# A change to a kernel

A Trainium2 kernel in Tile. Each change is traced through the code before it is run; then its result is given, and at the end why.

## The inputs

From the reference program:

~~~python
kernel_name = 'mk_seq_preln_d1_jaxref_r2_0b256b'
~~~

The reference program's inputs, by name, type and shape:

~~~text
L0_attn_x: float32 [8, 2048, 512]
L0_attn_A_log: float32 [512, 16]
L0_attn_D: float32 [512]
L0_attn_x_proj_w: float32 [96, 512]
L0_attn_dt_proj_w: float32 [512, 64]
L0_attn_dt_proj_b: float32 [512]
L0_ffn_weight_q: int8 [512, 512]
L0_ffn_weight_scale: float32 [512]
L0_ffn_bias: float32 [512]
~~~

## The kernel

This version passes the check below.

~~~python
from contextlib import ExitStack
import concourse.bass as bass
import concourse.tile as tile
from concourse import mybir
from concourse.bass import ds, ts
from concourse.masks import make_identity
from concourse._compat import with_exitstack
F32 = mybir.dt.float32
BF16 = mybir.dt.bfloat16
I8 = mybir.dt.int8
I32 = mybir.dt.int32
AF = mybir.ActivationFunctionType
ALU = mybir.AluOpType
AX = mybir.AxisListType
P = 128
T = 512
LN_EPS = 1e-05
Q_EPS = 1e-06
ROUND = 12582912.0
DIAG_STATES = [1, 4, 9, 13]
PREP_AT = dict(
    stats=(-19, -17, -15, -13),
    aggregate=(-18, -16, -14, -12),
    rstd=-11,
    norm=(5, 6, 7, 8),
    xnt_pe=(10, 12, 14, 16),
    xnt_act=(11, 13, 15, 17),
    xp_pe=(18, 19, 20, 22),
    xp_act=23,
    bt_pe=24,
    bt_act=25,
    dt_pe=(27, 29, 31, 33),
    softplus=(28, 30, 32, 34),
    dlt_pe=(36, 38, 40, 42),
    du=(37, 39, 41, 43),
)
POST_AT = dict(
    load=(0, 6),
    residual=(8, 10, 12, 13),
    stats=(15, 18, 20, 22),
    aggregate=(16, 19, 21, 23),
    rstd=23,
    norm=(29, 31, 33, 34),
    amax=(33, 36),
    scales=37,
    inverses=41,
    add_bias=(39, 43),
    rnd=(46, 47, 48, 49),
    q_pe=(50, 53, 59, 65),
    q_act=(52, 55, 61, 67),
    o_pe=(56, 62, 68, 71),
    o_out=(58, 64, 70, 73),
    add_x1=(65, 74),
    store=(71, 80),
)
LATE_AT = dict(
    load=(0, 6),
    residual=(8, 10, 12, 13),
    stats=(15, 18, 20, 22),
    aggregate=(16, 19, 21, 23),
    rstd=23,
    norm=(25, 27, 29, 30),
    amax=(28, 31),
    scales=33,
    inverses=36,
    add_bias=(35, 39),
    rnd=(37, 38, 39, 40),
    q_pe=(38, 41, 47, 53),
    q_act=(40, 43, 49, 55),
    o_pe=(44, 50, 56, 59),
    o_out=(46, 52, 58, 61),
    add_x1=(53, 61),
    store=(60, 66),
)
SKIP_AT = (45, 47, 49, 51)
EXP_NONE = (28, 29, 30, 31, 32, 33, 34)
EXP_TWO = (23, 25, 35, 36, 37, 39, 41)
@with_exitstack
def kernel_body(
    ctx: ExitStack,
    tc: tile.TileContext,
    x: bass.AP,
    a_log: bass.AP,
    d_skip: bass.AP,
    xproj_t: bass.AP,
    dtproj_t: bass.AP,
    dt_b: bass.AP,
    wq_t: bass.AP,
    w_scale: bass.AP,
    bias: bass.AP,
    out: bass.AP,
):
    nc = tc.nc
    B, L, DM = x.shape
    N = a_log.shape[1]
    R = dtproj_t.shape[0]
    E = xproj_t.shape[1]
    OUT = w_scale.shape[0]
    ND = DM // P
    NT = T // P
    G = 4
    NG = N // G
    NPAIR = N // 2
    CPB = L // T
    NCHUNK = B * CPB
    assert OUT == T == DM
    xf = x.flatten_outer_dims().rearrange("(k c p) d -> k p c d", p=P, c=NT)
    of = out.flatten_outer_dims()
    const = ctx.enter_context(tc.tile_pool(name="const", bufs=1))
    xpool = ctx.enter_context(tc.tile_pool(name="xp", bufs=3))
    chan = ctx.enter_context(tc.tile_pool(name="chan", bufs=2))
    bcp = ctx.enter_context(tc.tile_pool(name="bc", bufs=3))
    work = ctx.enter_context(tc.tile_pool(name="work", bufs=2))
    small = ctx.enter_context(tc.tile_pool(name="small", bufs=6))
    dram = ctx.enter_context(tc.tile_pool(name="dram", bufs=2, space=bass.MemoryType.DRAM))
    diagd = ctx.enter_context(tc.tile_pool(name="diagd", bufs=1, space=bass.MemoryType.DRAM))
    ps_y = ctx.enter_context(tc.tile_pool(name="ps_y", bufs=1, space=bass.MemoryType.PSUM))
    ps_b = ctx.enter_context(tc.tile_pool(name="ps_b", bufs=3, space=bass.MemoryType.PSUM))
    ps_m = ctx.enter_context(tc.tile_pool(name="ps_m", bufs=1, space=bass.MemoryType.PSUM))
    pin = tc.keep_in_program_order
    xn = {}
    def load_x(k):
        t = xpool.tile([P, NT, DM], F32, tag="x", name=f"x_{k}")
        pin(nc.sync.dma_start(out=t, in_=xf[k]))
        xn[k] = t
    x_0 = xpool.tile([P, NT, DM], F32, tag="x", name="x_0")
    for i in range(NT):
        pin(nc.sync.dma_start(out=x_0[:, i, :], in_=xf[0][:, i, :]))
    xn[0] = x_0
    ident = const.tile([P, P], F32, name="ident")
    make_identity(nc, ident)
    alog_sb = const.tile([P, ND, N], F32, name="alog_sb")
    pin(nc.scalar.dma_start(out=alog_sb, in_=a_log.rearrange("(c p) n -> p c n", p=P)))
    xproj_sb = const.tile([P, ND, E], F32, name="xproj_sb")
    pin(nc.scalar.dma_start(out=xproj_sb, in_=xproj_t.rearrange("(c p) e -> p c e", p=P)))
    dtproj_sb = const.tile([P, DM], F32, name="dtproj_sb")
    pin(nc.gpsimd.memset(dtproj_sb, 0.0))
    pin(nc.scalar.dma_start(out=dtproj_sb[:R], in_=dtproj_t))
    xp = const.tile([P, T], F32, name="xp")
    pin(nc.gpsimd.memset(xp, 0.0))
    dtb_sb = const.tile([P, ND], F32, name="dtb_sb")
    pin(nc.scalar.dma_start(out=dtb_sb, in_=dt_b.rearrange("(c p) -> p c", p=P)))
    dsk_sb = const.tile([P, ND], F32, name="dsk_sb")
    pin(nc.scalar.dma_start(out=dsk_sb, in_=d_skip.rearrange("(c p) -> p c", p=P)))
    if NCHUNK > 1:
        load_x(1)
    wq_i32 = work.tile([P, ND, OUT // 4], I32, tag="hc", bufs=3, name="wq_i32")
    pin(nc.sync.dma_start(out=wq_i32, in_=wq_t.rearrange("(c p) o -> p c o", p=P)))
    nhalf = const.tile([P, NT], F32, name="nhalf")
    pin(nc.gpsimd.memset(nhalf, -0.5))
    zeros = work.tile([P, T], F32, tag="hc", bufs=3, name="zeros")
    pin(nc.vector.memset(zeros, 0.0))
    a_exp = const.tile([P, ND, N], F32, name="a_exp")
    pin(nc.scalar.activation(a_exp, alog_sb, AF.Exp))
    warm = small.tile([P, NT], F32, tag="warm", bufs=1, name="warm")
    pin(nc.scalar.activation(warm, nhalf, AF.Softplus))
    a_neg = const.tile([P, ND, N], F32, name="a_neg")
    diag_d = const.tile([P, ND, P], F32, name="diag_d")
    wq_sb = const.tile([P, ND, OUT], BF16, name="wq_sb")
    ws_b = const.tile([P, OUT], F32, name="ws_b")
    bias_b = const.tile([P, OUT], F32, name="bias_b")
    state = [const.tile([P, ND], F32, name=f"state_{n}") for n in range(N)]
    DIAG = DIAG_STATES
    dg_dram = [diagd.tile([len(DIAG), P, NT, P], F32, name=f"dg_{j}") for j in range(2)]
    def is_diag(k, n):
        return n in DIAG or (k == 0 and n == 0)
    def zero_diagonals(j):
        for i in range(len(DIAG)):
            pin(nc.sync.dma_start(out=dg_dram[j][i], in_=zeros.rearrange("p (i t) -> p i t", t=P)))
    def late_constants():
        pin(nc.vector.tensor_scalar(a_neg, a_exp, -1.0, None, ALU.mult))
    def gpsimd_constants():
        for d in range(ND):
            pin(
                nc.gpsimd.tensor_scalar(
                    diag_d[:, d, :], ident, dsk_sb[:, d : d + 1], None, ALU.mult
                )
            )
        pin(nc.gpsimd.tensor_copy(wq_sb, wq_i32.bitcast(I8)))
    SLOTS = N * ND
    xn_t, delta, b_t = {}, {}, {}
    cts, bcs = {}, {}
    sts = {}
    mvs, nmrs, rstds, x1, zs, qts = {}, {}, {}, {}, {}, {}
    das, pbs, bts, hs, hcs, ys = {}, {}, {}, {}, {}, {}
    def stats(key, i, n, src):
        if i == 0:
            mvs[key] = small.tile([P, n, 2], F32, tag=f"mv{n}", name=f"mv_{key}")
        st = small.tile([P, 6], F32, tag="st", name=f"st_{key}_{i}")
        pin(nc.vector.bn_stats(st, src))
        sts[key, i] = st
    def aggregate(key, i):
        pin(nc.vector.bn_aggr(mvs[key][:, i, :], sts.pop((key, i))))
    def rstd_of(key, n):
        ve = small.tile([P, n], F32, tag="ve", name=f"ve_{key}")
        pin(nc.gpsimd.tensor_scalar(ve, mvs[key][:, :, 1], LN_EPS, None, ALU.add))
        rstd = small.tile([P, n], F32, tag="rstd", name=f"rstd_{key}")
        pin(nc.gpsimd.tensor_tensor(rstd, ve, nhalf[:, :n], ALU.pow))
        nm = small.tile([P, n], F32, tag="nm", name=f"nm_{key}")
        pin(nc.gpsimd.tensor_scalar(nm, mvs.pop(key)[:, :, 0], -1.0, None, ALU.mult))
        nmr = small.tile([P, n], F32, tag="nmr", name=f"nmr_{key}")
        pin(nc.gpsimd.tensor_tensor(nmr, nm, rstd, ALU.mult))
        nmrs[key], rstds[key] = nmr, rstd
    def store_diagonals(k):
        dg = dg_dram[k % 2]
        for j, n in enumerate(DIAG):
            pin(
                nc.sync.dma_start(
                    out=bass.AP(
                        tensor=dg.tensor,
                        offset=dg.offset + j * P * NT * P,
                        ap=[[NT * P + 1, P], [P, NT]],
                    ),
                    in_=b_t[k][:, :, n],
                )
            )
    def misc(name):
        return ps_m.tile([P, T], F32, tag="ps", name=name)
    def prep(k):
        key = f"a{k}"
        st = {}
        def norm(i):
            pin(
                nc.scalar.activation(
                    xn[k][:, i, :],
                    xn[k][:, i, :],
                    AF.Identity,
                    bias=nmrs[key][:, i : i + 1],
                    scale=rstds[key][:, i : i + 1],
                )
            )
        def xnt_pe(d):
            pt = misc(f"pxn_{k}_{d}")
            for i in range(NT):
                pin(nc.tensor.transpose(pt[:, ts(i, P)], xn[k][:, i, ts(d, P)], ident))
            st["pt", d] = pt
        def xnt_act(d):
            if d == 0:
                xn_t[k] = chan.tile([P, ND, T], F32, tag="xnT", name=f"xnT_{k}")
            pin(nc.scalar.copy(xn_t[k][:, d, :], st.pop(("pt", d))))
        def xp_pe(d):
            if d == 0:
                st["pp"] = misc(f"pxp_{k}")
            pin(
                nc.tensor.matmul(
                    st["pp"][:E],
                    lhsT=xproj_sb[:, d, :],
                    rhs=xn_t[k][:, d, :],
                    start=(d == 0),
                    stop=(d == ND - 1),
                )
            )
        def xp_act():
            pin(nc.scalar.copy(xp[:E], st.pop("pp")[:E]))
            bc = dram.tile([N, T], F32, tag="bc", name=f"bc_{k}")
            pin(nc.sync.dma_start(out=bc, in_=xp[R + N : E]))
            bcs[k] = bc
        def bt_pe():
            pt = misc(f"pbt_{k}")
            for i in range(NT):
                pin(
                    nc.tensor.transpose(
                        pt[:, ds(i * E, E)], xp[:E, ts(i, P)], ident[:E, :E]
                    )
                )
            st["pbt"] = pt
        def bt_act():
            t = chan.tile([P, NT, N], F32, tag="BT", name=f"BT_{k}")
            pin(
                nc.scalar.copy(
                    t, st.pop("pbt")[:, : NT * E].rearrange("p (i e) -> p i e", e=E)[:, :, R : R + N]
                )
            )
            b_t[k] = t
            store_diagonals(k)
        def dt_pe(d):
            pd = misc(f"pdt_{k}_{d}")
            pin(
                nc.tensor.matmul(
                    pd, lhsT=dtproj_sb[:, ts(d, P)], rhs=xp, start=True, stop=True
                )
            )
            st["pd", d] = pd
        def softplus(d):
            if d == 0:
                delta[k] = chan.tile([P, ND, T], F32, tag="delta", name=f"delta_{k}")
            pin(
                nc.scalar.activation(
                    delta[k][:, d, :], st.pop(("pd", d)), AF.Softplus, bias=dtb_sb[:, d : d + 1]
                )
            )
        def dlt_pe(i):
            pt = misc(f"pdl_{k}_{i}")
            for d in range(ND):
                pin(nc.tensor.transpose(pt[:, ts(d, P)], delta[k][:, d, ts(i, P)], ident))
            st["pdl", i] = pt
        def du(i):
            t = xn[k][:, i, :]
            pin(nc.vector.tensor_tensor(t, st.pop(("pdl", i)), t, ALU.mult))
        at = PREP_AT
        each = dict(
            stats=lambda i: stats(key, i, NT, xn[k][:, i, :]),
            aggregate=lambda i: aggregate(key, i),
            norm=norm,
            xnt_pe=xnt_pe,
            xnt_act=xnt_act,
            xp_pe=xp_pe,
            dt_pe=dt_pe,
            softplus=softplus,
            dlt_pe=dlt_pe,
            du=du,
        )
        once = dict(rstd=lambda: rstd_of(key, NT), xp_act=xp_act, bt_pe=bt_pe, bt_act=bt_act)
        steps = []
        for name, step in each.items():
            for i, slot in enumerate(at[name]):
                steps.append((slot, lambda step=step, i=i: step(i)))
        for name, step in once.items():
            steps.append((at[name], step))
        return sorted(steps, key=lambda at: at[0])
    def prep_first(second):
        x = xn[0]
        mv = small.tile([P, NT, 2], F32, tag=f"mv{NT}", name="mv_0")
        ve = small.tile([P, NT], F32, tag="ve", name="ve_0")
        rstd = small.tile([P, NT], F32, tag="rstd", name="rstd_0")
        nmr = small.tile([P, NT], F32, tag="nmr", name="nmr_0")
        xnt = chan.tile([P, ND, T], F32, tag="xnT", name="xnT_0")
        xn_t[0] = xnt
        dl = chan.tile([P, ND, T], F32, tag="delta", name="delta_0")
        delta[0] = dl
        bt = chan.tile([P, NT, N], F32, tag="BT", name="BT_0")
        b_t[0] = bt
        pts, pps = {}, {}
        def measure(i):
            st = small.tile([P, 6], F32, tag="st", name=f"st_0_{i}")
            pin(nc.vector.bn_stats(st, x[:, i, :]))
            pin(nc.vector.bn_aggr(mv[:, i, :], st))
            one = slice(i, i + 1)
            pin(nc.vector.tensor_scalar(ve[:, one], mv[:, i, 1:2], LN_EPS, None, ALU.add))
            pin(nc.gpsimd.tensor_tensor(rstd[:, one], ve[:, one], nhalf[:, one], ALU.pow))
        def norm(i):
            one = slice(i, i + 1)
            pin(
                nc.vector.tensor_scalar(
                    nmr[:, one], mv[:, i, 0:1], -1.0, rstd[:, one], ALU.mult, ALU.mult
                )
            )
            pin(
                nc.scalar.activation(
                    x[:, i, :], x[:, i, :], AF.Identity, bias=nmr[:, one], scale=rstd[:, one]
                )
            )
        def turn(i):
            pt = ps_b.tile([P, T], F32, tag="b", name=f"pxn_0_{i}")
            for d in range(ND):
                pin(nc.tensor.transpose(pt[:, ts(d, P)], x[:, i, ts(d, P)], ident))
            pts[i] = pt
        def turned(i):
            pin(
                nc.scalar.copy(
                    xnt[:, :, ts(i, P)], pts.pop(i).rearrange("p (d t) -> p d t", t=P)
                )
            )
        def project(i):
            pp = misc(f"pxp_0_{i}")
            for d in range(ND):
                pin(
                    nc.tensor.matmul(
                        pp[:E, :P],
                        lhsT=xproj_sb[:, d, :],
                        rhs=xnt[:, d, ts(i, P)],
                        start=(d == 0),
                        stop=(d == ND - 1),
                    )
                )
            pin(nc.vector.tensor_copy(xp[:E, ts(i, P)], pp[:E, :P]))
        def dt(i):
            for d in range(ND):
                if i == 0:
                    pps[d] = ps_y.tile([P, T], F32, tag=f"y{d}", name=f"pdt_0_{d}")
                pin(
                    nc.tensor.matmul(
                        pps[d][:, ts(i, P)],
                        lhsT=dtproj_sb[:, ts(d, P)],
                        rhs=xp[:, ts(i, P)],
                        start=True,
                        stop=True,
                    )
                )
        pw = misc("pwarm")
        for _ in range(9):
            pin(nc.tensor.matmul(pw[:, :P], lhsT=ident, rhs=ident, start=True, stop=True))
        measure(0)
        measure(1)
        norm(0)
        turn(0)
        measure(2)
        norm(1)
        turn(1)
        turned(0)
        measure(3)
        norm(2)
        turn(2)
        turned(1)
        late_constants()
        norm(3)
        project(0)
        turn(3)
        turned(2)
        turned(3)
        project(1)
        dt(0)
        project(2)
        dt(1)
        project(3)
        dt(2)
        bc = dram.tile([N, T], F32, tag="bc", name="bc_0")
        pin(nc.sync.dma_start(out=bc, in_=xp[R + N : E]))
        bcs[0] = bc
        for step in second[:4]:
            step()
        dt(3)
        pbt = ps_b.tile([P, T], F32, tag="b", name="pbt_0")
        for i in range(NT):
            pin(nc.tensor.transpose(pbt[:, ds(i * E, E)], xp[:E, ts(i, P)], ident[:E, :E]))
        pin(
            nc.vector.tensor_copy(
                bt, pbt[:, : NT * E].rearrange("p (i e) -> p i e", e=E)[:, :, R : R + N]
            )
        )
        load_c(0)
        for s in range(2):
            bts[s] = work.tile([P, NT, P], F32, tag="dg", bufs=2, name=f"dg_0_{s}")
            for i in range(NT):
                pin(
                    nc.gpsimd.tensor_scalar(
                        bts[s][:, i, :], ident, bt[:, i, s : s + 1], None, ALU.mult
                    )
                )
        for d in range(ND):
            pin(
                nc.scalar.activation(
                    dl[:, d, :], pps[d], AF.Softplus, bias=dtb_sb[:, d : d + 1]
                )
            )
            pt = ps_b.tile([P, T], F32, tag="b", name=f"pdl_0_{d}")
            for i in range(NT):
                pin(nc.tensor.transpose(pt[:, ts(i, P)], dl[:, d, ts(i, P)], ident))
            t = x[:, :, ts(d, P)]
            pin(nc.vector.tensor_tensor(t, pt.rearrange("p (i d) -> p i d", d=P), t, ALU.mult))
            if d in (1, 2):
                b_pe(d - 1)
        for step in second[4:]:
            step()
        gpsimd_constants()
        zero_diagonals(0)
        store_diagonals(0)
        pin(nc.sync.dma_start(out=ws_b, in_=w_scale.partition_broadcast(P)))
        pin(nc.sync.dma_start(out=bias_b, in_=bias.partition_broadcast(P)))
        zero_diagonals(1)
    def post(k):
        key = f"f{k}"
        st = {}
        def load(j):
            t = work.tile([P, 2, DM], F32, tag="x1", bufs=3, name=f"x1_{k}_{j}")
            pin(nc.sync.dma_start(out=t, in_=xf[k][:, ds(2 * j, 2), :]))
            x1[k, j] = t
        def x1_of(i):
            return x1[k, i // 2][:, i % 2, :]
        def residual(i):
            pin(nc.vector.tensor_tensor(x1_of(i), ys.pop((k, i)), x1_of(i), ALU.add))
        def norm(i):
            if i == 0:
                zs[k] = work.tile([P, NT, DM], F32, tag="z", bufs=1, name=f"z_{k}")
            pin(
                nc.scalar.activation(
                    zs[k][:, i, :],
                    x1_of(i),
                    AF.Identity,
                    bias=nmrs[key][:, i : i + 1],
                    scale=rstds[key][:, i : i + 1],
                )
            )
        def add_bias(j):
            t = x1[k, j]
            b = bias_b.unsqueeze(1).to_broadcast([P, 2, OUT])
            pin(nc.gpsimd.tensor_tensor(t, t, b, ALU.add))
        def amax(j):
            if j == 0:
                st["am"] = small.tile([P, NT], F32, tag="am", name=f"am_{k}")
            two = slice(2 * j, 2 * j + 2)
            pin(
                nc.vector.tensor_reduce(
                    st["am"][:, two], zs[k][:, two, :], AX.X, ALU.max, apply_absolute_value=True
                )
            )
        def scales():
            xs = small.tile([P, NT], F32, tag="xs", name=f"xs_{k}")
            pin(nc.gpsimd.tensor_scalar(xs, st["am"], Q_EPS, 1.0 / 127.0, ALU.max, ALU.mult))
            st["xs"] = xs
        def inverses():
            rs = small.tile([P, NT], F32, tag="rs", name=f"rs_{k}")
            pin(nc.vector.reciprocal(rs, st["xs"]))
            st["rs"] = rs
        def rnd(i):
            z = zs[k][:, i, :]
            pin(nc.scalar.activation(z, z, AF.Copy, bias=ROUND, scale=st["rs"][:, i : i + 1]))
        def q_pe(i):
            pz = misc(f"pz_{k}_{i}")
            for d in range(ND):
                pin(nc.tensor.transpose(pz[:, ts(d, P)], zs[k][:, i, ts(d, P)], ident))
            st["pz", i] = pz
        def q_act(i):
            qt = work.tile([P, ND, P], BF16, tag="qT", name=f"qT_{k}_{i}")
            pin(
                nc.scalar.activation(
                    qt, st.pop(("pz", i)).rearrange("p (d t) -> p d t", t=P), AF.Copy, bias=-ROUND
                )
            )
            qts[i] = qt
        def o_pe(i):
            po = misc(f"po_{k}_{i}")
            qt = qts.pop(i)
            for d in range(ND):
                pin(
                    nc.tensor.matmul(
                        po, lhsT=qt[:, d, :], rhs=wq_sb[:, d, :], start=(d == 0), stop=(d == ND - 1)
                    )
                )
            st["po", i] = po
        def o_out(i):
            pin(
                nc.vector.scalar_tensor_tensor(
                    zs[k][:, i, :],
                    st.pop(("po", i)),
                    st["xs"][:, i : i + 1],
                    ws_b,
                    ALU.mult,
                    ALU.mult,
                )
            )
        def add_x1(j):
            o = zs[k][:, ds(2 * j, 2), :]
            pin(nc.gpsimd.tensor_tensor(o, o, x1.pop((k, j)), ALU.add))
        def store(j):
            pin(
                nc.sync.dma_start(
                    out=of[ds(k * T + 2 * j * P, 2 * P), :].rearrange("(c p) d -> p c d", p=P),
                    in_=zs[k][:, ds(2 * j, 2), :],
                )
            )
        at = POST_AT if k < NCHUNK - 2 else LATE_AT
        each = dict(
            residual=residual,
            stats=lambda i: stats(key, i, NT, x1_of(i)),
            aggregate=lambda i: aggregate(key, i),
            norm=norm,
            rnd=rnd,
            q_pe=q_pe,
            q_act=q_act,
            o_pe=o_pe,
            o_out=o_out,
        )
        pair = dict(load=load, amax=amax, add_bias=add_bias, add_x1=add_x1, store=store)
        once = dict(rstd=lambda: rstd_of(key, NT), scales=scales, inverses=inverses)
        steps = []
        for name, step in (each | pair).items():
            for i, slot in enumerate(at[name]):
                steps.append((slot, lambda step=step, i=i: step(i)))
        for name, step in once.items():
            steps.append((at[name], step))
        return sorted(steps, key=lambda at: at[0])
    LAST = NCHUNK * N
    def exp_unit(u):
        s, d = divmod(u, ND)
        if s >= LAST:
            return
        k, n = divmod(s, N)
        t = work.tile([P, T], F32, tag="da", bufs=10, name=f"da_{k}_{n}_{d}")
        pin(nc.scalar.activation(t, delta[k][:, d, :], AF.Exp, scale=a_neg[:, d, n : n + 1]))
        das[u] = t
    def bt_piece(s, i):
        if s >= LAST:
            return
        k, n = divmod(s, N)
        if is_diag(k, n):
            if i == 0:
                bts[s] = work.tile([P, NT, P], F32, tag="dg", bufs=2, name=f"dg_{k}_{n}")
                pin(nc.sync.dma_start(out=bts[s], in_=dg_dram[k % 2][DIAG.index(n)]))
            return
        if i == 0:
            bts[s] = work.tile([P, NT, DM], F32, tag="bT", bufs=3, name=f"bT_{k}_{n}")
        pin(
            nc.scalar.activation(
                bts[s][:, i, :], xn[k][:, i, :], AF.Copy, scale=b_t[k][:, i, n : n + 1]
            )
        )
    def b_pe(u):
        s, d = divmod(u, ND)
        if s >= LAST:
            return
        k, n = divmod(s, N)
        pb = ps_b.tile([P, T], F32, tag="b", name=f"pb_{k}_{n}_{d}")
        for i in range(NT):
            if is_diag(k, n):
                pin(
                    nc.tensor.matmul(
                        pb[:, ts(i, P)],
                        lhsT=xn[k][:, i, ts(d, P)],
                        rhs=bts[s][:, i, :],
                        start=True,
                        stop=True,
                    )
                )
            else:
                pin(nc.tensor.transpose(pb[:, ts(i, P)], bts[s][:, i, ts(d, P)], ident))
        pbs[u] = pb
    def scan(u):
        s, d = divmod(u, ND)
        k, n = divmod(s, N)
        if d == 0:
            hs[s] = work.tile([P, ND, T], F32, tag="h", bufs=3, name=f"h_{k}_{n}")
        pin(
            nc.vector.tensor_tensor_scan(
                hs[s][:, d, :],
                das.pop(u),
                pbs.pop(u),
                0.0 if k % CPB == 0 else state[n][:, d : d + 1],
                ALU.mult,
                ALU.add,
            )
        )
    def load_c(s):
        if s >= LAST:
            return
        k, n = divmod(s, N)
        t = bcp.tile([P, 2, T], F32, tag="c", name=f"c_{k}_{n}")
        pin(nc.sync.dma_start(out=t, in_=bcs[k][ds(n, 2), :].partition_broadcast(P)))
        cts[s // 2] = t
    def c_mult(s):
        if s < 0 or s >= LAST - 1:
            return
        k, n = divmod(s, N)
        h = hs.pop(s)
        if k % CPB != CPB - 1:
            pin(nc.gpsimd.tensor_copy(state[n], h[:, :, T - 1]))
        hc = work.tile([P, ND, T], F32, tag="hc", bufs=3, name=f"hc_{k}_{n}")
        c = cts[s // 2][:, n % 2, :]
        pin(nc.gpsimd.tensor_tensor(hc, h, c.unsqueeze(1).to_broadcast([P, ND, T]), ALU.mult))
        hcs[s] = hc
    def y_pe(s, i):
        if s < 0 or s >= LAST - 1:
            return
        k, n = divmod(s, N)
        if n == 0:
            y = ps_y.tile([P, DM], F32, tag=f"y{i}", name=f"y_{k}_{i}")
            ys[k, i] = y
        y = ys[k, i]
        for d in range(ND):
            pin(
                nc.tensor.matmul(
                    y[:, ts(d, P)],
                    lhsT=hcs[s][:, d, ts(i, P)],
                    rhs=ident,
                    is_transpose=True,
                    start=(n == 0 and d == 0),
                    stop=(n == N - 1 and d == ND - 1),
                    skip_group_check=True,
                )
            )
    def skip_pe(k, i):
        for d in range(ND):
            pin(
                nc.tensor.matmul(
                    ys[k, i][:, ts(d, P)],
                    lhsT=xn_t[k][:, d, ts(i, P)],
                    rhs=diag_d[:, d, :],
                    start=False,
                    stop=False,
                    skip_group_check=True,
                )
            )
    def finish():
        k, s = NCHUNK - 1, LAST - 1
        h = hs.pop(s)
        hc = work.tile([P, ND, T], F32, tag="hc", bufs=3, name=f"hc_{k}_{N - 1}")
        c = cts[s // 2][:, (N - 1) % 2, :]
        for d in range(ND):
            pin(nc.vector.tensor_tensor(hc[:, d, :], h[:, d, :], c, ALU.mult))
            for i in range(NT):
                pin(
                    nc.tensor.matmul(
                        ys[k, i][:, ts(d, P)],
                        lhsT=hc[:, d, ts(i, P)],
                        rhs=ident,
                        is_transpose=True,
                        start=False,
                        stop=(d == ND - 1),
                        skip_group_check=True,
                    )
                )
        mv = small.tile([P, NT, 2], F32, tag=f"mv{NT}", name="mv_last")
        am = small.tile([P, NT], F32, tag="am", name="am_last")
        xs = small.tile([P, NT], F32, tag="xs", name="xs_last")
        rs = small.tile([P, NT], F32, tag="rs", name="rs_last")
        ve = small.tile([P, NT], F32, tag="ve", name="ve_last")
        rstd = small.tile([P, NT], F32, tag="rstd", name="rstd_last")
        nmr = small.tile([P, NT], F32, tag="nmr", name="nmr_last")
        z_all = work.tile([P, NT, DM], F32, tag="z", bufs=1, name="z_last")
        def x1_of(i):
            return x1[k, i // 2][:, i % 2, :]
        def measure(i):
            one = slice(i, i + 1)
            t = x1_of(i)
            pin(nc.vector.tensor_tensor(t, ys.pop((k, i)), t, ALU.add))
            st = small.tile([P, 6], F32, tag="st", name=f"st_last_{i}")
            pin(nc.vector.bn_stats(st, t))
            pin(nc.vector.bn_aggr(mv[:, i, :], st))
            pin(nc.vector.tensor_scalar(ve[:, one], mv[:, i, 1:2], LN_EPS, None, ALU.add))
            pin(nc.gpsimd.tensor_tensor(rstd[:, one], ve[:, one], nhalf[:, one], ALU.pow))
        def norm(i):
            one = slice(i, i + 1)
            pin(
                nc.vector.tensor_scalar(
                    nmr[:, one], mv[:, i, 0:1], -1.0, rstd[:, one], ALU.mult, ALU.mult
                )
            )
            pin(
                nc.scalar.activation(
                    z_all[:, i, :], x1_of(i), AF.Identity, bias=nmr[:, one], scale=rstd[:, one]
                )
            )
        def quantise(i):
            one = slice(i, i + 1)
            z = z_all[:, i, :]
            pin(
                nc.vector.tensor_reduce(
                    am[:, one], z, AX.X, ALU.max, apply_absolute_value=True
                )
            )
            pin(
                nc.vector.tensor_scalar(
                    xs[:, one], am[:, one], Q_EPS, 1.0 / 127.0, ALU.max, ALU.mult
                )
            )
            pin(nc.vector.reciprocal(rs[:, one], xs[:, one]))
            pin(nc.scalar.activation(z, z, AF.Copy, bias=ROUND, scale=rs[:, one]))
            pin(nc.gpsimd.tensor_tensor(x1_of(i), x1_of(i), bias_b, ALU.add))
            pz = ps_b.tile([P, T], F32, tag="b", name=f"pz_last_{i}")
            for d in range(ND):
                pin(nc.tensor.transpose(pz[:, ts(d, P)], z[:, ts(d, P)], ident))
            qt = work.tile([P, ND, P], BF16, tag="qT", name=f"qT_last_{i}")
            pin(
                nc.scalar.activation(
                    qt, pz.rearrange("p (d t) -> p d t", t=P), AF.Copy, bias=-ROUND
                )
            )
            po = ps_y.tile([P, T], F32, tag=f"y{i}", name=f"po_last_{i}")
            for d in range(ND):
                pin(
                    nc.tensor.matmul(
                        po, lhsT=qt[:, d, :], rhs=wq_sb[:, d, :], start=(d == 0), stop=(d == ND - 1)
                    )
                )
            return po
        def output(i, po):
            o = z_all[:, i, :]
            pin(
                nc.vector.scalar_tensor_tensor(
                    o, po, xs[:, i : i + 1], ws_b, ALU.mult, ALU.mult
                )
            )
            adder = nc.vector if i == NT - 1 else nc.gpsimd
            pin(adder.tensor_tensor(o, o, x1_of(i), ALU.add))
            pin(nc.sync.dma_start(out=of[ds(k * T + i * P, P), :], in_=o))
        pos = {}
        measure(0)
        measure(1)
        norm(0)
        measure(2)
        norm(1)
        pos[0] = quantise(0)
        measure(3)
        norm(2)
        pos[1] = quantise(1)
        norm(3)
        pos[2] = quantise(2)
        output(0, pos[0])
        pos[3] = quantise(3)
        for i in range(1, NT):
            output(i, pos[i])
    todo = [[] for _ in range((NCHUNK + 2) * SLOTS)]
    def plan(first, steps):
        for slot, step in steps:
            todo[first + slot].append(step)
    prep_of = [prep(k) for k in range(NCHUNK)]
    prep_first([step for slot, step in prep_of[1] if slot < 0] if NCHUNK > 1 else [])
    ahead = 7
    for u in range(ahead):
        exp_unit(u)
    for k in range(NCHUNK):
        plan(k * SLOTS, [(SKIP_AT[i], lambda k=k, i=i: skip_pe(k, i)) for i in range(NT)])
        if k < NCHUNK - 1:
            plan((k + 1) * SLOTS, post(k))
        if k + 1 < NCHUNK:
            plan(k * SLOTS, [at for at in prep_of[k + 1] if at[0] >= 0 or k > 0])
    for u in range(NCHUNK * SLOTS + 11):
        k, slot = divmod(u, SLOTS)
        s, d = divmod(u, ND)
        if d == 0:
            c_mult(s - 1)
            if s % 2 == 0:
                load_c(s + 2)
        for _ in range(0 if slot in EXP_NONE else 2 if slot in EXP_TWO else 1):
            exp_unit(ahead)
            ahead += 1
        if k < NCHUNK:
            bt_piece(s + 2, d)
            b_pe(u + 2)
            scan(u)
        y_pe(*divmod(u - 11, ND))
        for step in todo[u]:
            step()
        if slot == 2 and k + 2 < NCHUNK:
            load_x(k + 2)
        if k == NCHUNK - 1 and slot in (55, 62):
            j = (55, 62).index(slot)
            t = work.tile([P, 2, DM], F32, tag="x1", bufs=3, name=f"x1_{k}_{j}")
            pin(nc.sync.dma_start(out=t, in_=xf[k][:, ds(2 * j, 2), :]))
            x1[k, j] = t
    finish()
_OUT = "out_0_dram"
def kernel(
    L0_attn_x,
    L0_attn_A_log,
    L0_attn_D,
    L0_attn_x_proj_w,
    L0_attn_dt_proj_w,
    L0_attn_dt_proj_b,
    L0_ffn_weight_q,
    L0_ffn_weight_scale,
    L0_ffn_bias,
):
    import numpy as _np
    import concourse.bacc as _bacc
    from concourse.bass_utils import run_bass_kernel_spmd as _run
    given = {
        "x": _np.asarray(L0_attn_x),
        "a_log": _np.asarray(L0_attn_A_log),
        "d_skip": _np.asarray(L0_attn_D),
        "xproj_t": _np.asarray(L0_attn_x_proj_w).T,
        "dtproj_t": _np.asarray(L0_attn_dt_proj_w).T,
        "dt_b": _np.asarray(L0_attn_dt_proj_b),
        "wq_t": _np.ascontiguousarray(_np.asarray(L0_ffn_weight_q).T).view(_np.int32),
        "w_scale": _np.asarray(L0_ffn_weight_scale),
        "bias": _np.asarray(L0_ffn_bias),
    }
    nc = _bacc.Bacc("TRN2", target_bir_lowering=False, num_devices=1)
    arrays, args = {}, []
    for name, a in given.items():
        a = _np.ascontiguousarray(a)
        arrays[f"in_{name}_dram"] = a
        args.append(
            nc.dram_tensor(
                f"in_{name}_dram", a.shape, mybir.dt.from_np(a.dtype), kind="ExternalInput"
            ).ap()
        )
    shape = given["x"].shape
    args.append(nc.dram_tensor(_OUT, shape, F32, kind="ExternalOutput").ap())
    with tile.TileContext(nc) as tc:
        kernel_body(tc, *args)
    r = _run(nc, [arrays], core_ids=[0])
    return r.results[0][_OUT]
~~~

## The check

Each version is built for the chip and then run in the instruction-level simulator with its race detector on. The run must end, and the outputs must be finite and agree with the reference within bounds. A version can fail by a data race, a semaphore race, a deadlock, NaN or inf, wrong values, a read of memory that it has not written, or a refusal by the build. The simulator fills memory that was never written with NaN and refuses most reads of bytes that still belong to an earlier tile. Tile gives a tile its slot at its first write; tiles of one tag take their slots in the order in which the code first writes them, while other ready work may be reordered; a deadlock over slots is found when the kernel is built.

## Change 1, to the kernel above

~~~diff
--- before.py
+++ after.py
@@ -13,6 +13,7 @@
 ALU = mybir.AluOpType
 AX = mybir.AxisListType
 P = 128
+HALF = 64
 T = 512
 LN_EPS = 1e-05
 Q_EPS = 1e-06
@@ -36,7 +37,7 @@
 )
 POST_AT = dict(
     load=(0, 6),
-    residual=(8, 10, 12, 13),
+    residual=(9, 11, 12, 13),
     stats=(15, 18, 20, 22),
     aggregate=(16, 19, 21, 23),
     rstd=23,
@@ -55,7 +56,7 @@
 )
 LATE_AT = dict(
     load=(0, 6),
-    residual=(8, 10, 12, 13),
+    residual=(9, 11, 12, 13),
     stats=(15, 18, 20, 22),
     aggregate=(16, 19, 21, 23),
     rstd=23,
@@ -72,6 +73,7 @@
     add_x1=(53, 61),
     store=(60, 66),
 )
+Y_BEHIND = 9
 SKIP_AT = (45, 47, 49, 51)
 EXP_NONE = (28, 29, 30, 31, 32, 33, 34)
 EXP_TWO = (23, 25, 35, 36, 37, 39, 41)
@@ -595,13 +597,16 @@
                 bts[s][:, i, :], xn[k][:, i, :], AF.Copy, scale=b_t[k][:, i, n : n + 1]
             )
         )
-    def b_pe(u):
+    def b_pe(u, between=lambda: None):
         s, d = divmod(u, ND)
         if s >= LAST:
+            between()
             return
         k, n = divmod(s, N)
         pb = ps_b.tile([P, T], F32, tag="b", name=f"pb_{k}_{n}_{d}")
         for i in range(NT):
+            if i == 1:
+                between()
             if is_diag(k, n):
                 pin(
                     nc.tensor.matmul(
@@ -648,26 +653,29 @@
         c = cts[s // 2][:, n % 2, :]
         pin(nc.gpsimd.tensor_tensor(hc, h, c.unsqueeze(1).to_broadcast([P, ND, T]), ALU.mult))
         hcs[s] = hc
-    def y_pe(s, i):
-        if s < 0 or s >= LAST - 1:
-            return
-        k, n = divmod(s, N)
-        if n == 0:
-            y = ps_y.tile([P, DM], F32, tag=f"y{i}", name=f"y_{k}_{i}")
-            ys[k, i] = y
-        y = ys[k, i]
+    def y_pe(v):
+        pairs = []
+        for half, at in ((0, v), (1, v - 3)):
+            s, i = divmod(at, ND)
+            if 0 <= s < LAST - 1:
+                pairs.append((s, i, half))
         for d in range(ND):
-            pin(
-                nc.tensor.matmul(
-                    y[:, ts(d, P)],
-                    lhsT=hcs[s][:, d, ts(i, P)],
-                    rhs=ident,
-                    is_transpose=True,
-                    start=(n == 0 and d == 0),
-                    stop=(n == N - 1 and d == ND - 1),
-                    skip_group_check=True,
-                )
-            )
+            for s, i, half in pairs:
+                k, n = divmod(s, N)
+                if n == 0 and d == 0 and half == 0:
+                    ys[k, i] = ps_y.tile([P, DM], F32, tag=f"y{i}", name=f"y_{k}_{i}")
+                rows = ds(half * HALF, HALF)
+                pin(
+                    nc.tensor.matmul(
+                        ys[k, i][:, ds(d * P + half * HALF, HALF)],
+                        lhsT=hcs[s][rows, d, ts(i, P)],
+                        rhs=ident[rows, rows],
+                        is_transpose=True,
+                        start=(n == 0 and d == 0 and half == 0),
+                        stop=(n == N - 1 and d == ND - 1 and half == 1),
+                        skip_group_check=True,
+                    )
+                )
     def skip_pe(k, i):
         for d in range(ND):
             pin(
@@ -804,7 +812,7 @@
             plan((k + 1) * SLOTS, post(k))
         if k + 1 < NCHUNK:
             plan(k * SLOTS, [at for at in prep_of[k + 1] if at[0] >= 0 or k > 0])
-    for u in range(NCHUNK * SLOTS + 11):
+    for u in range(NCHUNK * SLOTS + Y_BEHIND + 3):
         k, slot = divmod(u, SLOTS)
         s, d = divmod(u, ND)
         if d == 0:
@@ -816,9 +824,10 @@
             ahead += 1
         if k < NCHUNK:
             bt_piece(s + 2, d)
-            b_pe(u + 2)
+            b_pe(u + 2, lambda: y_pe(u - Y_BEHIND))
             scan(u)
-        y_pe(*divmod(u - 11, ND))
+        else:
+            y_pe(u - Y_BEHIND)
         for step in todo[u]:
             step()
         if slot == 2 and k + 2 < NCHUNK:
~~~

### Trace

**Step 1. The hunks in order.**
- `HALF = 64` and `Y_BEHIND = 9` are new constants.
- `residual` moves from (8, 10, 12, 13) to (9, 11, 12, 13) in both tables. These are the Vector reads of the PSUM tags `y0` to `y3` (`ps_y`, bufs=1).
- `b_pe` takes a callback `between`, called after its first 128-column matmul, or alone when `s >= LAST`.
- `y_pe(v)` replaces the four full transposes per call. It issues up to eight 64-row ones: half 0 for unit v and half 1 for unit v-3, alternating over d.
- The main loop runs to `NCHUNK * SLOTS + Y_BEHIND + 3`. `y_pe` goes inside `b_pe` while `k < NCHUNK`, and alone in the `else`.

**Step 2. Are the operands of the new matmul legal and right?** `lhsT=hcs[s][rows, d, ts(i, P)]` is [64, 128], `rhs=ident[rows, rows]` is [64, 64] and the output is [128, 64] fp32 at columns `d * P + half * HALF`. For half 1, rows 64 to 127 meet the diagonal block of `ident` at 64 to 127, which is an identity. Start partitions are 0 and 64, both allowed row positions. The two halves fill columns 0-63 and 64-127 of each d block, the same 128 columns as before. The operands stand.

**Step 3. Does accumulation survive?** `start=(n == 0 and d == 0 and half == 0)` clears the bits of the whole bank on all quadrants. The other first writes, half 1 of n=0 included, find clear bits on their own columns and overwrite; later n add. Half 1 of n=0 for i=0 comes at v=3, three calls after the start, with no second start between. `skip_pe` is at slots 45 to 51, long after both halves of n=0. `finish` uses start=False on full rows. The sums are whole.

**Step 4. Is `hcs` alive for the later half?** With ND = 4, `hcs[s]` is written at u = 4s+4. Half 0 of i=0 reads at u = 4s+9; half 1 of i=3 reads at u = 4s+3+3+9 = 4s+15. Tag `hc` has bufs=3, and s+3 is written at u = 4s+16. Closed by one slot.

**Step 5. Do the loop ends cover every unit?** The last unit of `y_pe` is 4·LAST-5. Its half 1 comes at v = 4·LAST-2, u = 4·LAST+7; the loop reaches 4·LAST+11. Negative v gives s < 0 and is skipped. Nothing is dropped.

**Step 6. Is the old y tile read before the new one takes its slot?** Take SLOTS = 64 (16 states; `DIAG_STATES` reaches 13). Old bank i gets its last half 1 at slot 8+i of the next chunk. The new tile's first write is at slot 9+i: 9, 10, 11, 12. The residual reads are at 9, 11, 12, 13, and `todo[u]` runs after `b_pe`. So each new first write is traced before the read that frees its slot. Can that wait close a cycle?

At slot 10 TensorE stops at the new `y1`, waiting for `residual(1)`. Ahead of that on Vector are `scan` of slots 10 and 11, whose pb tiles came from `b_pe` at slots 8 and 9, complete before the stop. For slot 11 the read needs `scan` of slot 12, fed from slot 10; for slot 12, `scan` of slot 13, fed from slot 11. At slot 9 the scan's pb was fed at slot 7. The da tiles are seven units or so ahead on ScalarE, before `xnt_act` at slot 11. The x1 loads are at slots 0 and 6. No cycle among the engines. Whether `keep_in_program_order` binds across engines is not printed; if it did, the build would see a slot deadlock. This stays a secondary risk.

**Step 7. Which row tiles meet in one bank?** Half 0 uses array rows 0-63, half 1 rows 64-127. The Trainium skill's PSUM page says different row tiles may not access one bank at the same time, that software must prevent it, and that such pairs raise the collision error at four or more fp32 columns. Here there are 64. TensorE queue order is therefore not enough between different row tiles.

Inside one call, half 0 writes bank v mod 4 and half 1 writes (v-3) mod 4 = (v+1) mod 4. For v=8 the order is y0, y1, y0, y1, and so on: concurrent tiles in different banks. This is safe.

**Step 8. And between consecutive calls?** `y_pe(8)` ends with half 1 on y1, and `y_pe(9)` begins with half 0 on y1: the same bank and the other row tile. In the steady state three matmuls of the current `b_pe` and the first of the next stand between them. Those use all 128 rows, so they occupy both row groups and separate the halves. A middle trip closes there.

**Step 9. Does that separation hold at the end?** In the last chunk at slot 62, u+2 = 4·LAST, so `if s >= LAST: between(); return` issues no full matmul. Trips:
- u = 4·LAST-2: v = 4·LAST-11. Half 0 is s=LAST-3, i=1 on y1. Half 1 is unit 4·LAST-14, s=LAST-4, i=2 on y2. The last instruction is half 1, d=3 on y2.
- u = 4·LAST-1: v = 4·LAST-10. The first instruction is half 0, d=0, s=LAST-3, i=2 on y2.

Does anything on TensorE stand between? `LATE_AT` has its last `o_pe` at 59, the skips end at 51, and prep has no next chunk. Slot 62's extra action is a DMA load. So the queue holds rows 64-127 into y2, then rows 0-63 into y2, directly. Does a data wait separate them? `hcs[LAST-3]` was already read by the previous call; there is no new wait.

The `else` repeats this at u = 4·LAST and on: each call ends on bank (v+1) mod 4 with half 1, and the next begins there with half 0, while both halves are valid (v < 4·LAST-4).

**Step 10. Could their disjoint columns or Tile's tracking save it?** The columns differ, but the rule is by bank and quadrant, and both outputs cover all 128 partitions. Matmuls on distinct row groups start about 4 ns apart by the TensorE page, so they overlap. No semaphore is placed between two TensorE writes here. The suspicion stands.

**Step 11. Weighing.** Operands, accumulation, buffer lives and loop ends close. The order of new y writes against residual reads is tight and rests partly on an unprinted builder rule. The firm finding is the tail, where full-row matmuls vanish and two row tiles write one bank back to back. The forecast is a PSUM bank conflict, with the slot deadlock a lesser chance, and a pass possible.

Verdict before the run: it fails with a data race (chance of passing: 30 in 100).

### Result

The version failed with a data race.

~~~text
PsumBankConflict: PSUM bank conflict (core 0): PE WRITE(y_0_0_477) and the earlier PE WRITE(y_0_0_477) both use PSUM bank 0, partitions 0-31, and nothing orders them: the earlier instruction is PE instruction #158 and engine PE is only synchronized with PE instructions through #141. PSUM collision: two Tensor Engine matmuls from different row tiles (stationary operands at SBUF partitions 64 and 0, tiling mode 64x128) write the same PSUM bank quadrant (partitions 0-127 and 0-127) without ordering. The PE array runs different row tiles of one tiling mode concurrently; on trn2 this is NRT error 1004 (PSUM_COLLISION) at 4 or more fp32 columns per matmul and silently wrong sums at 1-2 columns.
Prior Instruction I-536 :  PE Matmult out=[dt.float32@y_0_0_477_set+448:[[512, 128], [1, 64]]] in=[dt.float32@ident_91_set+8256:[[128, 64], [1, 64]], dt.float32@hc_0_0_413_set+132608:[[2048, 64], [1, 128]]] start_tensor_calc=False stop_tensor_calc=False is_transpose=True tile_size=(64, 128) tile_position=(64, 0) 
Current Instruction I-552 :  PE Matmult wait:S[Pool_49]>=30 out=[dt.float32@y_0_0_477_set:[[512, 128], [1, 64]]] in=[dt.float32@ident_91_set:[[128, 64], [1, 64]], dt.float32@hc_0_1_457_set:[[2048, 64], [1, 128]]] start_tensor_calc=False stop_tensor_calc=False is_transpose=True tile_size=(64, 128) tile_position=(0, 0) 
~~~

## Trying a fix

The earlier write, PE #158, reads rows 64-127 of `hc_0_0` into column 448 of `y_0_0`: half 1, d=3 of `y_pe(3)`. The current write is half 0, d=0 of `y_pe(4)` from `hc_0_1`. Both use bank 0, one call apart. Step 8 trusted the full-row matmuls between them, but they order nothing. The real order comes through `ps_b`: `b_pe(u + 2)` waits for `scan(u - 1)`, hence for `b_pe(u - 1)`, three loops back. That covers half 0 to half 1, but not `v - 3` followed by the next s. A repair must keep adjacent visits to a bank on one row tile. Shifting the lag cannot do this, because the visits recur every four calls. The tail without `b_pe` needs no opposite halves at all.

~~~diff
--- before.py
+++ after.py
@@ -656,22 +656,24 @@
     def y_pe(v):
         pairs = []
-        for half, at in ((0, v), (1, v - 3)):
+        for late, at in ((0, v), (1, v - 3)):
             s, i = divmod(at, ND)
-            if 0 <= s < LAST - 1:
-                pairs.append((s, i, half))
+            if 0 <= s < (LAST - 4 if late else LAST - 1):
+                pairs.append((s, i, late))
         for d in range(ND):
-            for s, i, half in pairs:
+            for s, i, late in pairs:
                 k, n = divmod(s, N)
-                if n == 0 and d == 0 and half == 0:
+                if n == 0 and d == 0 and late == 0:
                     ys[k, i] = ps_y.tile([P, DM], F32, tag=f"y{i}", name=f"y_{k}_{i}")
-                rows = ds(half * HALF, HALF)
+                size = HALF if s < LAST - 4 else P
+                base = (s + i + late) % 2 * HALF if s < LAST - 4 else 0
+                rows = ds(base, size)
                 pin(
                     nc.tensor.matmul(
-                        ys[k, i][:, ds(d * P + half * HALF, HALF)],
+                        ys[k, i][:, ds(d * P + base, size)],
                         lhsT=hcs[s][rows, d, ts(i, P)],
                         rhs=ident[rows, rows],
                         is_transpose=True,
-                        start=(n == 0 and d == 0 and half == 0),
-                        stop=(n == N - 1 and d == ND - 1 and half == 1),
+                        start=(n == 0 and d == 0 and late == 0),
+                        stop=(n == N - 1 and d == ND - 1 and late == 1),
                         skip_group_check=True,
                     )
~~~

The late half of s and the first half of s+1 now share a row tile, and opposite halves in a bank lie at least three calls apart, behind a `ps_b` wait. The last split late visit is at u = 4·LAST-5, before `b_pe` stops; later units use full rows. Three calls in four still pair both row tiles. The main risk is a half-row write beside a full-row one, which `skip_pe` and `finish` already bring. Chance of passing: 77 in 100.

The patched version passed the check.

The patched version passed, so the simulator found every opposite-half pair in a bank ordered and accepted the half-row and full-row neighbours; it was not run on a chip. The patch cures the fault. Two sentences written before the run went too far. The message shows only that the checker takes no order from full-row matmuls, not that they order nothing on a chip. Nor must adjacent visits to a bank share a row tile: the patch leaves the first and late half of one s on opposite tiles, which a wait through another engine orders, and only the late half of s and the first half of s+1 were moved onto one tile. It gives up mixed row tiles in every call with i = 3, and the split itself from s = LAST - 4. The flip and the full-row tail were not tested apart. No other place needs mending.

## Why change 1 failed

Rule, from the message and the PSUM page of the Trainium skill: two TensorE writes from different row tiles of one tiling mode must not meet unordered in one bank and quadrant; queue order does not suffice.

Before the change, every write to a `ys[k, i]` bank used all 128 rows and so a single tile position, and queue order was enough.

Chip (not run): whether full-row matmuls separate the reported pair there is left open. At the failing version's tail such pairs stand back to back with 64 columns, which the PSUM page measured as error 1004 from 4 columns.

The trace in hindsight. The forecast was right. Step 7 supplied the deciding rule, and step 8 named the right kind of pair, half 1 closing a call and half 0 opening the next on one bank.

Step 8 goes wrong in "separate the halves. A middle trip closes there." That the full-row matmuls occupy both row groups is true, but the checker reports such a pair with full-row work between; the closing rested on a guess.

Step 11 looks for the conflict only in the tail, and so places it too late: it is met first at n = 0 and 1 of chunk 0. The tail pairs of step 9 recount correctly but were not reached.

Step 6's slot deadlock is settled: the program was built, and the patched version, which keeps that order of writes and reads, passed.

To carry over. When a matmul is split into row tiles, check for each PSUM bank and quadrant that only one row tile of the tiling mode writes it, or that every two writes from different row tiles of that mode are ordered by a semaphore wait, directly or through another engine, that covers the earlier write, or by an explicit drain between them; do not take full-row matmuls between them as an order unless a page states it.
